# Layer-1 input projections and bias rescheduled within each 16-step body

A Trainium2 kernel in raw Bass, reviewed for correctness before it was run.

## The reference

~~~python
import numpy as np
import jax
import jax.numpy as jnp
def _softmax(x, axis=-1):
    return jax.nn.softmax(x, axis=axis)
def _gelu(x):
    return jax.nn.gelu(x, approximate=True)
def _silu(x):
    return jax.nn.silu(x)
def _sigmoid(x):
    return jax.nn.sigmoid(x)
def _layernorm(x, axis=-1, eps=1e-05):
    m = jnp.mean(x, axis=axis, keepdims=True)
    v = jnp.var(x, axis=axis, keepdims=True)
    return (x - m) / jnp.sqrt(v + eps)
def _scatter_add(tgt, idx, src, axis=0):
    return tgt.at[idx].add(src)
def _segment_sum(src, seg, n):
    return jax.ops.segment_sum(src, seg, n)
kernel_name = 'mk_cond_resid_d2_seqx_r8_c2f0b0'
def setup_inputs(seed: int=0):
    np.random.seed(seed)
    _w = jnp.asarray
    def _rec_inputs():
        import jax
        import jax.numpy as jnp
        _rk = jax.random.key(seed)
        x = -0.000125 + 0.9999 * jax.random.normal(jax.random.fold_in(_rk, 1), (32, 128, 128), jnp.float32)
        _lenS = 128 - jax.random.randint(jax.random.fold_in(_rk, 7), (32,), 0, max(1, 128 // 4) + 1, jnp.int32)
        _lenS2 = 128 - jax.random.randint(jax.random.fold_in(_rk, 8), (32,), 0, max(1, 128 // 4) + 1, jnp.int32)
        cond_1024 = -0.00493535 + 1.00056 * jax.random.normal(jax.random.fold_in(_rk, 11), (32, 128), jnp.float32)
        return (x, cond_1024)
    x, cond_1024 = _rec_inputs()
    def _L0_cond_setup():
        import jax, jax.numpy as jnp
        import numpy as np
        import math
        N, T, D, H = (64, 64, 128, 128)
        key = jax.random.key(seed)
        k1, k2, k3, k4 = jax.random.split(key, 4)
        x = jax.random.normal(k1, (N, T, D), dtype=jnp.float32)
        h0 = jax.random.normal(k2, (N, H), dtype=jnp.float32)
        Wx = jax.random.normal(k3, (D, 4 * H), dtype=jnp.float32) / math.sqrt(D)
        Wh = jax.random.normal(k4, (H, 4 * H), dtype=jnp.float32) / math.sqrt(H)
        b = jnp.zeros((4 * H,), dtype=jnp.float32)
        return {'x': x, 'h0': h0, 'Wx': Wx, 'Wh': Wh, 'b': b}
    _L0_cond_all = _L0_cond_setup()
    _L0_cond_in = {k: v for k, v in _L0_cond_all.items() if k in ('Wx', 'Wh', 'b')}
    del _L0_cond_all
    def _L1_cond_setup():
        import jax, jax.numpy as jnp
        from jax import lax
        import numpy as np
        B, T, U = (64, 64, 128)
        key = jax.random.key(seed)
        k1, k2, k3 = jax.random.split(key, 3)
        x = jax.random.normal(k1, (B, T, U), dtype=jnp.float32)
        h0 = jax.random.normal(k2, (B, U), dtype=jnp.float32)
        limit = float(np.sqrt(6.0 / (2 * U + 2 * U)))
        weight = jax.random.uniform(k3, (2 * U, 2 * U), minval=-limit, maxval=limit, dtype=jnp.float32)
        bias = jnp.zeros((2 * U,), dtype=jnp.float32)
        return {'x': x, 'h0': h0, 'weight': weight, 'bias': bias}
    _L1_cond_all = _L1_cond_setup()
    _L1_cond_in = {k: v for k, v in _L1_cond_all.items() if k in ('weight', 'bias')}
    del _L1_cond_all
    return {'x': x, 'cond_1024': cond_1024, 'L0_cond_Wx': _L0_cond_in['Wx'], 'L0_cond_Wh': _L0_cond_in['Wh'], 'L0_cond_b': _L0_cond_in['b'], 'L1_cond_weight': _L1_cond_in['weight'], 'L1_cond_bias': _L1_cond_in['bias']}
def reference(x, cond_1024, L0_cond_Wx, L0_cond_Wh, L0_cond_b, L1_cond_weight, L1_cond_bias):
    import jax
    import jax.numpy as jnp
    def _L0_cond_ref(x, h0, Wx, Wh, b):
        import jax, jax.numpy as jnp
        import numpy as np
        import math
        N, T, D, H = (64, 64, 128, 128)
        Hdim = h0.shape[1]
        xW = jnp.einsum('ntd,dg->ntg', x, Wx) + b
        def step(carry, xw_t):
            prev_h, prev_c = carry
            a = xw_t + prev_h @ Wh
            i = jax.nn.sigmoid(a[:, :Hdim])
            f = jax.nn.sigmoid(a[:, Hdim:2 * Hdim])
            o = jax.nn.sigmoid(a[:, 2 * Hdim:3 * Hdim])
            g = jnp.tanh(a[:, 3 * Hdim:])
            next_c = f * prev_c + i * g
            next_h = o * jnp.tanh(next_c)
            return ((next_h, next_c), next_h)
        c0 = jnp.zeros_like(h0)
        _, hs = jax.lax.scan(step, (h0, c0), jnp.swapaxes(xW, 0, 1))
        return jnp.swapaxes(hs, 0, 1)
    def _L1_cond_ref(x, h0, weight, bias):
        import jax, jax.numpy as jnp
        from jax import lax
        import numpy as np
        B, T, U = (64, 64, 128)
        units = h0.shape[-1]
        def step(h, xt):
            cell_inputs = jnp.concatenate([xt, h], axis=-1)
            m = cell_inputs @ weight + bias
            g_act = m[:, :units]
            c_act = m[:, units:]
            c = jnp.tanh(c_act)
            g = jax.nn.sigmoid(g_act + 1.0)
            h_new = g * h + (1.0 - g) * c
            return (h_new, h_new)
        xs = jnp.swapaxes(x, 0, 1)
        _, ys = lax.scan(step, h0, xs)
        return jnp.swapaxes(ys, 0, 1)
    x = x + _L0_cond_ref(x, cond_1024, L0_cond_Wx, L0_cond_Wh, L0_cond_b)
    x = x + _L1_cond_ref(x, cond_1024, L1_cond_weight, L1_cond_bias)
    return x
_drawn_inputs = setup_inputs
def setup_inputs(seed=0):
    import zlib
    import numpy as np
    out = dict(_drawn_inputs(seed))
    spreads = {'L0_cond_b': (0.0, 0.1), 'L1_cond_bias': (0.0, 0.1)}
    factors = {}
    for name, (base, spread) in spreads.items():
        noise = np.random.default_rng([zlib.crc32(name.encode()), seed]).standard_normal(out[name].shape)
        drawn = base * np.exp(spread * noise) if base else spread * noise
        out[name] = jnp.asarray(drawn.astype(out[name].dtype))
    for name, factor in factors.items():
        out[name] = (out[name] * factor).astype(out[name].dtype)
    return out
~~~

## The kernel before

This version passed the check below.

~~~python
import concourse.bass as bass
from concourse import mybir
from contextlib import ExitStack
F32 = mybir.dt.float32
F16 = mybir.dt.float16
BF16 = mybir.dt.bfloat16
ALU = mybir.AluOpType
ACT = mybir.ActivationFunctionType
P = 128
N = 32
T = 128
GS = 8
HS = 4
HALVES = T // HS
BODY = 16
SLOTS = BODY // HS
CHUNKS = SLOTS + 2
RING = 8
PARTS = 4
QUADRANT = 32
ONE_ROW = 3 * QUADRANT
GATE_F, GATE_I, GATE_G, GATE_O = range(4)
NG = 4
BEGIN = (1, 3, 5, 7)
EARLY_GATES = (GATE_G, GATE_O, GATE_I)
LIFT = 64.0
FP16_MAX = 65504.0
WARM = 13
def two_layer_recurrence(nc, xt, early_in, wh, w_forget, b, w1, out_t):
    xt_h = xt.rearrange("d (g c) -> g d c", g=HALVES)
    out_h = out_t.rearrange("d (g c) -> g d c", g=HALVES)
    ctx = ExitStack()
    with ctx:
        def sb(name, shape, dt=F32):
            return ctx.enter_context(nc.sbuf_tensor(name, shape, dt))
        def bank(name):
            return ctx.enter_context(nc.psum_tensor(name, [P, 512], F32))
        def sem(name):
            return ctx.enter_context(nc.semaphore(name))
        early = sb("early", [P, N + 3 * P + CHUNKS * HS * N])
        condT, xT = early[:, 3 * P:3 * P + N], early[:, 3 * P + N:]
        wx_s = {q: early[:, at * P:(at + 1) * P] for at, q in enumerate(EARLY_GATES)}
        w_f = sb("w_f", [P, 2 * P])
        wh_raw = sb("wh_raw", [P, 3 * P])
        wh_rest = sb("wh_rest", [P, 3 * P])
        wh_third = sb("wh_third", [P, 3 * P], BF16)
        wh_scaled = sb("wh_scaled", [P, 3 * P])
        wh_fp16 = sb("wh_fp16", [P, 3 * P], F16)
        w1_raw = sb("w1_raw", [P, 2, 2 * P])
        w1x_gate = sb("w1x_gate", [P, P])
        w1x_scaled = sb("w1x_scaled", [P, 2 * P])
        w1x_rest = sb("w1x_rest", [P, 2 * P])
        w1x_third = sb("w1x_third", [P, 2 * P], BF16)
        w1x_fp16 = sb("w1x_fp16", [P, 2 * P], F16)
        w1h_scaled = sb("w1h_scaled", [P, 2 * P])
        bias_rows = sb("bias_rows", [NG + 2, P])
        bias_rest = sb("bias_rest", [NG + 2, P])
        bias_lhs = sb("bias_lhs", [P, P], BF16)
        pick_sum = sb("pick_sum", [P, NG + 2])
        pick = sb("pick", [P, NG + 2], BF16)
        ident = sb("ident", [P, P])
        blank = sb("blank", [P, SLOTS])
        cond_half = sb("cond_half", [P, N])
        hT = sb("hT", [P, RING, N])
        h_high = sb("h_high", [P, PARTS, N], F16)
        h_low = sb("h_low", [P, PARTS, N], F16)
        scan_add = sb("scan_add", [P, N, 2])
        cell_kept = sb("cell_kept", [P, N])
        out_gate = sb("out_gate", [P, N])
        acts1 = sb("acts1", [P, 3, RING, N])
        pair1 = sb("pair1", [P, 2, N])
        x1T = sb("x1T", [P, RING, N])
        outT = sb("outT", [P, SLOTS, HS * N])
        last = sb("last", [P, 4, N])
        gate_banks = [bank(f"gate_{name}") for name in "figo"]
        cell_bank, act_bank = bank("cell_bank"), bank("act_bank")
        cell = cell_bank[:, 0:2 * N].rearrange("p (n two) -> p n two", two=2)
        tanh_c = act_bank[:, 0:N]
        spare = GS * N
        forget = gate_banks[GATE_F][:, spare:spare + N]
        scan_mul = act_bank[:, N:3 * N].rearrange("p (n two) -> p n two", two=2)
        a1 = [bank(f"a1_{i}") for i in range(2)]
        last_candidate = gate_banks[GATE_G][:, 0:N]
        x_in = [sem(f"x_in{i}") for i in range(CHUNKS)]
        ahead_used = sem("ahead_used")
        w_f_in, wh_in, w1x_in, w1h_in = sem("w_f_in"), sem("wh_in"), sem("w1x_in"), sem("w1h_in")
        b_in = sem("b_in")
        out_free = [sem(f"out_free{i}") for i in range(SLOTS)]
        ident_zero, ident_ready = sem("ident_zero"), sem("ident_ready")
        pick_step, pick_ready, bias_ready = sem("pick_step"), sem("pick_ready"), sem("bias_ready")
        zeros_ready = sem("zeros_ready")
        wh_split, wh_scaled_ready, fp16_ready = sem("wh_split"), sem("wh_scaled_ready"), sem("fp16_ready")
        half_ready = sem("half_ready")
        w1_gate_ready, w1_scaled, w1_split = [sem(f"w1_{n}") for n in ("gate_ready", "scaled", "split")]
        f_summed, i_summed, g_summed, o_summed = [sem(f"{n}_summed") for n in "figo"]
        o_ready = sem("o_ready")
        f_ready, tanh_c_ready, cell_ready = sem("f_ready"), sem("tanh_c_ready"), sem("cell_ready")
        scan_in_ready = sem("scan_in_ready")
        high_ready, h_ready, low_ready = sem("high_ready"), sem("h_ready"), sem("low_ready")
        a1_summed, acts1_ready = sem("a1_summed"), sem("acts1_ready")
        pair1_ready = sem("pair1_ready")
        u_ready = sem("u_ready")
        x1_ready, out_ready = sem("x1_ready"), sem("out_ready")
        last_step, last_half = sem("last_step"), sem("last_half")
        block = ctx.enter_context(nc.Block())
        def upper(ap):
            return ap.bitcast(BF16).rearrange("p (n two) -> p n two", two=2)[:, :, 1]
        def parts_of(scaled, rest, third, q):
            columns = slice(q * P, (q + 1) * P)
            return upper(scaled[:, columns]), upper(rest[:, columns]), third[:, columns]
        def u_of(j):
            return acts1[:, 1, j % RING, :]
        def gate_step(q, j):
            k = (j - BEGIN[q]) % GS
            return gate_banks[q][:, k * N:(k + 1) * N]
        def a1_step(j):
            o = (j + HS) % GS * 2 * N
            return a1[(j + HS) // GS % 2][:, o:o + 2 * N]
        def schedule(body):
            for s0 in range(0, T, BODY):
                body(s0, s0 == 0, s0 == T - BODY)
        @block.gpsimd
        def _(pool):
            nc.gpsimd.memset(ident[:, :], 0.0).then_inc(ident_zero, 1)
            pool.wait_ge(ident_zero, 1)
            nc.gpsimd.affine_select(out=ident[:, :], in_=ident[:, :], compare_op=ALU.not_equal, fill=1.0,
                                    base=0, pattern=[[-1, P]], channel_multiplier=1).then_inc(ident_ready, 1)
            pool.wait_ge(x_in[0], 16)
            nc.gpsimd.tensor_scalar(cond_half[:, :], condT[:, :], 0.5, None, ALU.mult).then_inc(half_ready, 1)
            nc.gpsimd.tensor_scalar(u_of(RING - 1), condT[:, :], 2.0, None, ALU.mult).then_inc(u_ready, 1)
            pool.wait_ge(wh_split, 4)
            for q in range(2):
                columns = slice(q * P, (q + 1) * P)
                pool.wait_ge(w1_scaled, q + 1)
                nc.gpsimd.tensor_tensor(w1x_rest[:, columns], w1x_scaled[:, columns], upper(w1x_scaled[:, columns]),
                                        ALU.subtract).then_inc(w1_split, 1)
            pool.wait_ge(w1_split, 2)
            pool.wait_ge(fp16_ready, 2)
            nc.gpsimd.tensor_tensor(w1x_third[:, :], w1x_rest[:, :], upper(w1x_rest[:, :]),
                                    ALU.subtract).then_inc(w1_split, 1)
        @block.sync
        def _(sp):
            def load_x(h, chunk):
                sp.dma_start(xT[:, chunk * HS * N:(chunk + 1) * HS * N], xt_h[h]).then_inc(x_in[chunk], 16)
            def store(h, slot):
                sp.wait_ge(out_ready, h + 1)
                sp.dma_start(out_h[h], outT[:, slot, :]).then_inc(out_free[slot], 16)
            sp.dma_start(early[:, 0:3 * P + N + HS * N], early_in).then_inc(x_in[0], 16)
            load_x(1, 1)
            sp.dma_start(w1_raw[:, 0, :], w1[:, 0:2 * P]).then_inc(w1x_in, 16)
            sp.dma_start(w_f[:, :], w_forget).then_inc(w_f_in, 16)
            sp.dma_start(w1_raw[:, 1, :], w1[:, 2 * P:4 * P]).then_inc(w1h_in, 16)
            load_x(2, 2)
            load_x(3, 3)
            for ahead in range(2):
                load_x(SLOTS + ahead, SLOTS + ahead)
            def body(b, load, load_ahead, last=False):
                for c in range(SLOTS):
                    h = SLOTS * b + c
                    if load_ahead and c == SLOTS - 1:
                        sp.wait_ge(ahead_used, b + 1)
                        for ahead in range(2):
                            load_x(SLOTS * (b + 2) + ahead, SLOTS + ahead)
                    if load:
                        sp.wait_ge(x1_ready, h + 1)
                        load_x(h + SLOTS, c)
                    if last and c == SLOTS - 1:
                        o = (HS - 1) * N
                        sp.wait_ge(out_ready, HALVES)
                        sp.dma_start(out_h[h][:, 0:o], outT[:, c, 0:o]).then_inc(last_half, 16)
                        sp.wait_ge(out_ready, HALVES + 1)
                        sp.dma_start(out_h[h][:, o:], outT[:, c, o:]).then_inc(out_free[c], 16)
                    else:
                        store(h, c)
            body(0, True, True)
            with sp.Fori(1, T // BODY - 2) as b_reg:
                body(b_reg, True, True)
            body(T // BODY - 2, True, False)
            body(T // BODY - 1, False, False, True)
            for slot in range(SLOTS):
                sp.wait_ge(out_free[slot], 16 * (1 + HALVES // SLOTS))
            sp.wait_ge(last_half, 16)
        @block.tensor
        def _(pe):
            def project0(q, first, steps, begins=True):
                k = (first - BEGIN[q]) % GS
                weights = w_f[:, 0:P] if q == GATE_F else wx_s[q]
                return nc.tensor.matmul(gate_banks[q][:, k * N:(k + steps) * N], weights,
                                        xT[:, first * N:(first + steps) * N], start=begins, stop=False,
                                        skip_group_check=True)
            def bias0(q, first, steps=GS, begins=False):
                k = (first - BEGIN[q]) % GS
                nc.tensor.matmul(gate_banks[q][:, k * N:(k + steps) * N], bias_lhs[:, :],
                                 pick[:, q:q + 1].to_broadcast([P, steps * N]),
                                 start=begins, stop=False, skip_group_check=True)
            def half1(first):
                o = (first + HS) % GS * 2 * N
                return a1[(first + HS) // GS % 2][:, o:o + HS * 2 * N].rearrange("p (t g n) -> p t g n", t=HS, g=2)
            def project1(q, first, begins=False):
                weights = w1x_gate[:, :] if q == 0 else w1_raw[:, 0, P:2 * P]
                nc.tensor.matmul(half1(first)[:, :, q, :], weights,
                                 xT[:, first * N:(first + HS) * N].rearrange("p (t n) -> p t n", t=HS),
                                 start=begins, stop=False, skip_group_check=True)
            def bias1(first, begins=False):
                nc.tensor.matmul(half1(first), bias_lhs[:, :],
                                 pick[:, NG:NG + 2].unsqueeze(1).unsqueeze(3).to_broadcast([P, HS, 2, N]),
                                 start=begins, stop=False, skip_group_check=True)
            def first_state(q, done):
                nc.tensor.matmul(gate_step(q, 0), wh_raw[:, (q - 1) * P:q * P], condT,
                                 start=False, stop=True, skip_group_check=True).then_inc(done, 1)
            def forget_sum(j):
                nc.tensor.matmul(gate_step(GATE_F, j), w_f[:, P:2 * P],
                                 hT[:, (j - 1) % RING, :], start=False, stop=True,
                                 skip_group_check=True).then_inc(f_summed, 1)
            def high(q, j):
                for weights in parts_of(wh_scaled, wh_rest, wh_third, q - 1):
                    nc.tensor.matmul(gate_step(q, j), weights, h_high[:, (j - 1) % PARTS, :],
                                     start=False, stop=False, skip_group_check=True)
            def low(q, j, done):
                nc.tensor.matmul(gate_step(q, j), wh_fp16[:, (q - 1) * P:q * P], h_low[:, (j - 1) % PARTS, :],
                                 start=False, stop=True, skip_group_check=True).then_inc(done, 1)
            def layer1_input(j):
                for q in range(2):
                    to = a1_step(j)[:, q * N:(q + 1) * N]
                    for weights in parts_of(w1x_scaled, w1x_rest, w1x_third, q):
                        nc.tensor.matmul(to, weights, h_high[:, j % PARTS, :],
                                         start=False, stop=False, skip_group_check=True)
                    mm = nc.tensor.matmul(to, w1x_fp16[:, q * P:(q + 1) * P], h_low[:, j % PARTS, :],
                                          start=False, stop=False, skip_group_check=True)
                return mm
            def layer1_first():
                pe.wait_ge(half_ready, 1)
                pe.wait_ge(w1h_in, 16)
                for q, state in ((0, cond_half[:, :]), (1, condT)):
                    nc.tensor.matmul(a1_step(0)[:, q * N:(q + 1) * N], w1_raw[:, 1, q * P:(q + 1) * P],
                                     state, start=q == 0, stop=False, skip_group_check=True)
            def input_whole(j, gate, candidate):
                for to, weights in ((candidate, w1_raw[:, 0, P:2 * P]), (gate, w1x_gate[:, :])):
                    mm = nc.tensor.matmul(to, weights, hT[:, j % RING, :], start=False, stop=False,
                                          skip_group_check=True)
                return mm
            def layer1_whole(r, j):
                if r == 1:
                    pe.wait_ge(w1_scaled, 3)
                pe.wait_ge(u_ready, r + 1)
                for q in range(2):
                    mm = nc.tensor.matmul(a1_step(j)[:, q * N:(q + 1) * N], w1h_scaled[:, q * P:(q + 1) * P],
                                          u_of(j - 1), start=False, stop=True, skip_group_check=True)
                mm.then_inc(a1_summed, 1)
            def layer1_last(j):
                pe.wait_ge(scan_in_ready, 2 * T - 1)
                nc.tensor.matmul(last_candidate, w1_raw[:, 0, P:2 * P], xT[:, j * N:(j + 1) * N],
                                 start=True, stop=False, skip_group_check=True)
                nc.tensor.matmul(last_candidate, bias_lhs[:, :], pick[:, NG + 1:NG + 2].to_broadcast([P, N]),
                                 start=False, stop=False, skip_group_check=True)
                pe.wait_ge(acts1_ready, T - 1)
                pe.wait_ge(h_ready, T)
                sums = ((1, last_candidate), (0, a1_step(j)[:, 0:N]))
                input_whole(j, sums[1][1], last_candidate)
                pe.wait_ge(u_ready, T)
                for q, to in sums:
                    nc.tensor.matmul(to, w1h_scaled[:, q * P:(q + 1) * P], u_of(j - 1),
                                     start=False, stop=True, skip_group_check=True).then_inc(a1_summed, 1)
            ones = nc.const_aps.tensor(1.0, [P, 1], BF16)
            def warm(times, to=a1[1][:, 0:2 * P], begins=True):
                for _ in range(times):
                    nc.tensor.matmul(to, ones.to_broadcast([P, P]),
                                     ones.to_broadcast([P, 2 * P]), start=begins, stop=True,
                                     skip_group_check=True)
            warm(WARM)
            pe.wait_ge(x_in[0], 16)
            project0(GATE_I, 0, 3)
            project0(GATE_O, 0, HS)
            pe.wait_ge(x_in[1], 16)
            project0(GATE_G, 0, 5)
            pe.wait_ge(pick_ready, 1)
            pe.wait_ge(bias_ready, 1)
            bias0(GATE_G, 0, 5)
            bias0(GATE_I, 0, 3)
            pe.wait_ge(wh_in, 16)
            first_state(GATE_G, g_summed)
            first_state(GATE_I, i_summed)
            bias0(GATE_O, 0, 7)
            first_state(GATE_O, o_summed)
            pe.wait_ge(w_f_in, 16)
            def body(s0, first, last):
                for j in range(BODY):
                    s, m, k = s0 + j, j // GS, j % GS
                    r, l = s - 1, (j - 1) % BODY
                    opens, ends, next1 = first and m == 0, last and m == 1, (m + 1) * GS
                    if not (first and j == 0):
                        pe.wait_ge(h_ready, s)
                        forget_sum(j)
                        if first and j == 1:
                            pe.wait_ge(wh_split, 3)
                        pe.wait_ge(high_ready, s)
                        high(GATE_G, j)
                        if first and j == 1:
                            pe.wait_ge(fp16_ready, 1)
                        pe.wait_ge(low_ready, s)
                        low(GATE_G, j, g_summed)
                        high(GATE_I, j)
                        low(GATE_I, j, i_summed)
                        if first and j == 1:
                            pe.wait_ge(wh_split, 4)
                        high(GATE_O, j)
                        low(GATE_O, j, o_summed)
                        if first and j == 1:
                            pe.wait_ge(w1x_in, 16)
                            project1(1, 0)
                            pe.wait_ge(w1_gate_ready, 1)
                            project1(0, 0)
                            bias1(0)
                            pe.wait_ge(w1_split, 3)
                            pe.wait_ge(fp16_ready, 2)
                            layer1_input(l).then_inc(a1_summed, 1)
                        else:
                            pe.wait_ge(acts1_ready, s - 1)
                            layer1_input(l)
                            if k == 6 and opens:
                                project1(0, next1)
                            elif k == 6 and not ends:
                                bias1(next1 + HS)
                            if k == 7 and opens:
                                project1(1, next1)
                            elif k == 7 and not ends:
                                project1(1, next1 + HS)
                            if first and k == 0 and m == 1:
                                bias1(GS)
                            layer1_whole(r, l)
                    a, b = j + 1, j + HS
                    a_steps, b_steps = (max(min(HS, BODY - t), 0) if ends else HS for t in (a, b))
                    if k == 0:
                        if m == 0:
                            pe.wait_ge(x_in[0], s0 + 16)
                            pe.wait_ge(x_in[1], s0 + 16)
                        if not (first and j == 0):
                            pe.wait_ge(scan_in_ready, 2 * s + 1)
                        project0(GATE_F, a, a_steps)
                    if k == 1 and not opens:
                        if not ends:
                            pe.wait_ge(x_in[2 if m == 0 else 4], s0 + 16)
                        pe.wait_ge(scan_in_ready, 2 * s + 1)
                        project0(GATE_F, b, b_steps, False)
                    if k == 2:
                        pe.wait_ge(scan_in_ready, 2 * s + 1)
                        project0(GATE_I, a, a_steps)
                    if k == 3:
                        if not ends:
                            pe.wait_ge(x_in[3 if m == 0 else 5], s0 + 16)
                        if not opens:
                            pe.wait_ge(scan_in_ready, 2 * s + 1)
                            project0(GATE_I, b, b_steps, False)
                    if k == 4:
                        pe.wait_ge(scan_in_ready, 2 * s + 1)
                        project0(GATE_G, a, a_steps)
                    if k == 5 and opens:
                        pe.wait_ge(scan_in_ready, 2 * s + 1)
                        project0(GATE_I, b - 2, HS, False)
                    elif k == 5 and not ends:
                        pe.wait_ge(scan_in_ready, 2 * s + 1)
                        project0(GATE_G, b, b_steps, False)
                    bias_steps = BODY - a if ends else GS
                    if k == 6:
                        pe.wait_ge(o_ready, s + 1)
                        bias0(GATE_O, a, bias_steps, True)
                    if k == 6:
                        project0(GATE_O, a, a_steps, False)
                    if k == 7 and not ends:
                        pe.wait_ge(o_ready, s + 1)
                        mm = project0(GATE_O, b, b_steps, False)
                        if m == 1:
                            mm.then_inc(ahead_used, 1)
                    if k in (0, 2, 4):
                        bias0((GATE_F, GATE_I, GATE_G)[k // 2], a, bias_steps)
                    if opens:
                        if k == 0:
                            layer1_first()
                        if k == 2:
                            pe.wait_ge(x_in[2], 16)
                            project0(GATE_F, b - 1, HS, False)
                        if k == 3:
                            pe.wait_ge(o_ready, s + 1)
                            project0(GATE_O, HS, 3, False)
                        if k in (3, 4):
                            project1(k - 3, HS, k == 3)
                        if k == 4:
                            bias1(HS)
                        if k == 5:
                            project0(GATE_G, b, b_steps, False)
                    elif first and k in (0, 2):
                        project1(k // 2, GS + HS, k == 0)
                    elif k == 2 and not ends:
                        bias1(next1)
                    elif first and k == 4:
                        bias1(GS + HS)
                        bias1(next1)
                    elif k in (1, 3, 5) and not ends:
                        project1(int(k == 3), next1 + k // 5 * HS, k == 5)
                    if ends and k in (1, 3):
                        warm(2, a1[0][:, 2 * P:4 * P], False)
                    if ends and k > 4:
                        warm({5: 3, 6: 1, 7: 4}[k])
            schedule(body)
            layer1_last(BODY - 1)
        @block.scalar
        def _(act):
            act.dma_start(bias_rows[:, :], b).then_inc(b_in, 16)
            act.dma_start(wh_raw[:, :], wh).then_inc(wh_in, 16)
            act.wait_ge(zeros_ready, 1)
            nc.scalar.activation(blank[:, 0:1], blank[:, 0:1], ACT.Sigmoid)
            act.wait_ge(wh_in, 16)
            for columns in (slice(0, 2 * P), slice(2 * P, 3 * P)):
                nc.scalar.activation(wh_scaled[:, columns], wh_raw[:, columns], ACT.Copy,
                                     scale=1.0 / LIFT).then_inc(wh_scaled_ready, 1)
            def scale_input(q):
                return nc.scalar.activation(w1x_scaled[:, q * P:(q + 1) * P], w1_raw[:, 0, q * P:(q + 1) * P],
                                            ACT.Copy, scale=0.5 * (q + 1) / LIFT)
            def scale_state(q):
                return nc.scalar.activation(w1h_scaled[:, q * P:(q + 1) * P], w1_raw[:, 1, q * P:(q + 1) * P],
                                            ACT.Copy, scale=0.25 * (q + 1))
            def gate(out, q, j, func):
                return nc.scalar.activation(out, gate_step(q, j), func)
            def gates(s, j, first):
                if not first:
                    act.wait_ge(f_summed, s)
                    gate(forget, GATE_F, j, ACT.Sigmoid).then_inc(f_ready, 1)
                act.wait_ge(g_summed, s + 1)
                gate(scan_add[:, :, 0], GATE_G, j, ACT.Tanh)
                act.wait_ge(i_summed, s + 1)
                gate(scan_mul[:, :, 1], GATE_I, j, ACT.Sigmoid).then_inc(scan_in_ready, 1)
                if first:
                    act.wait_ge(w1x_in, 16)
                    scale_input(0).then_inc(w1_scaled, 1)
                act.wait_ge(o_summed, s + 1)
                gate(out_gate[:, :], GATE_O, j, ACT.Sigmoid).then_inc(o_ready, 1)
                if first:
                    scale_input(1).then_inc(w1_scaled, 1)
            def state(s):
                act.wait_ge(cell_ready, s + 1)
                nc.scalar.activation(tanh_c[:, :], cell[:, :, 1], ACT.Tanh).then_inc(tanh_c_ready, 1)
                if s < T - 1:
                    nc.scalar.activation(cell_kept[:, :], cell[:, :, 1], ACT.Copy)
            def layer1(r, j):
                i = (j - 1) % RING
                act.wait_ge(a1_summed, r + 1)
                nc.scalar.activation(acts1[:, 0:3:2, i, :], a1_step(j).rearrange("p (g n) -> p g n", g=2),
                                     ACT.Tanh).then_inc(acts1_ready, 1)
            def body(s0, first, last):
                for j in range(BODY):
                    s = s0 + j
                    gates(s, j, first and j == 0)
                    state(s)
                    if first and j == 0:
                        nc.scalar.activation(w1x_gate[:, :], w1_raw[:, 0, 0:P], ACT.Copy,
                                             scale=0.5).then_inc(w1_gate_ready, 1)
                        act.wait_ge(w1h_in, 16)
                        scale_state(0)
                        scale_state(1).then_inc(w1_scaled, 1)
                    if not (first and j == 0):
                        layer1(s - 1, (j - 1) % BODY)
            def layer1_last(j):
                i = (j - 1) % RING
                act.wait_ge(a1_summed, T)
                nc.scalar.activation(acts1[:, 2, i, :], last_candidate, ACT.Tanh).then_inc(acts1_ready, 1)
                act.wait_ge(a1_summed, T + 1)
                nc.scalar.activation(acts1[:, 0, i, :], a1_step(j)[:, 0:N], ACT.Tanh).then_inc(acts1_ready, 1)
            schedule(body)
            layer1_last(BODY - 1)
        @block.vector
        def _(dve):
            steps = [0]
            def then(ins):
                steps[0] += 1
                ins.then_inc(pick_step, 1)
                dve.wait_ge(pick_step, steps[0])
            for slot in range(SLOTS):
                nc.vector.memset(blank[:, slot:slot + 1], 0.0).then_inc(out_free[slot], 16)
            nc.vector.memset(scan_mul.rearrange("p n two -> p (n two)"), 0.0)
            nc.vector.memset(scan_add[:, :, :].rearrange("p n two -> p (n two)"), 0.0).then_inc(zeros_ready, 1)
            then(nc.vector.memset(bias_lhs[:, :], 0.0))
            nc.vector.memset(bias_lhs[ONE_ROW:P, :], 1.0)
            dve.wait_ge(ident_ready, 1)
            then(nc.vector.tensor_tensor(pick_sum[:, :], ident[:, 0:NG + 2], ident[:, QUADRANT:QUADRANT + NG + 2],
                                         ALU.add))
            then(nc.vector.tensor_tensor(pick_sum[:, :], pick_sum[:, :],
                                         ident[:, 2 * QUADRANT:2 * QUADRANT + NG + 2], ALU.add))
            then(nc.vector.tensor_tensor(pick_sum[:, NG:NG + 1], pick_sum[:, NG:NG + 1],
                                         ident[:, ONE_ROW:ONE_ROW + 1], ALU.add))
            nc.vector.tensor_copy(pick[:, 0:NG], pick_sum[:, 0:NG])
            nc.vector.tensor_scalar(pick[:, NG:NG + 1], pick_sum[:, NG:NG + 1], 0.5, None, ALU.mult)
            nc.vector.tensor_copy(pick[:, NG + 1:NG + 2], pick_sum[:, NG + 1:NG + 2]).then_inc(pick_ready, 1)
            dve.wait_ge(b_in, 16)
            then(nc.vector.tensor_tensor(bias_rest[:, :], bias_rows[:, :], upper(bias_rows[:, :]), ALU.subtract))
            nc.vector.tensor_tensor(bias_lhs[0:NG + 2, :], bias_rest[:, :], upper(bias_rest[:, :]), ALU.subtract)
            nc.vector.tensor_copy(bias_lhs[QUADRANT:QUADRANT + NG + 2, :], upper(bias_rest[:, :]))
            nc.vector.tensor_copy(bias_lhs[2 * QUADRANT:2 * QUADRANT + NG + 2, :],
                                  upper(bias_rows[:, :])).then_inc(bias_ready, 1)
            split = (slice(0, 2 * P), slice(2 * P, 3 * P))
            for turn, columns in enumerate(split):
                dve.wait_ge(wh_scaled_ready, turn + 1)
                nc.vector.tensor_tensor(wh_rest[:, columns], wh_scaled[:, columns], upper(wh_scaled[:, columns]),
                                        ALU.subtract).then_inc(wh_split, 1)
            for turn, columns in enumerate(split):
                dve.wait_ge(wh_split, turn + 1)
                nc.vector.tensor_tensor(wh_third[:, columns], wh_rest[:, columns], upper(wh_rest[:, columns]),
                                        ALU.subtract).then_inc(wh_split, 1)
            def to_fp16(out, scaled):
                nc.vector.tensor_scalar(out, scaled, FP16_MAX, -FP16_MAX, ALU.min, ALU.max).then_inc(fp16_ready, 1)
            def keep(s):
                dve.wait_ge(f_ready, s)
                nc.vector.tensor_tensor(scan_add[:, :, 1], forget, cell_kept[:, :],
                                        ALU.mult).then_inc(scan_in_ready, 1)
            def scan(s):
                dve.wait_ge(scan_in_ready, 2 * s + 1)
                nc.vector.tensor_tensor_scan(cell[:, :, :].rearrange("p n two -> p (n two)"),
                                             scan_mul.rearrange("p n two -> p (n two)"),
                                             scan_add[:, :, :].rearrange("p n two -> p (n two)"),
                                             0.0, ALU.mult, ALU.add).then_inc(cell_ready, 1)
            def hidden(s, j):
                dve.wait_ge(tanh_c_ready, s + 1)
                nc.vector.tensor_tensor(hT[:, j % RING, :], out_gate[:, :], tanh_c[:, :], ALU.mult).then_inc(h_ready, 1)
                if s == T - 1:
                    return
                nc.vector.scalar_tensor_tensor(out=h_high[:, j % PARTS, :], in0=out_gate[:, :], scalar=LIFT,
                                               in1=tanh_c[:, :], op0=ALU.mult, op1=ALU.mult).then_inc(high_ready, 1)
            def hidden_low(s, j):
                dve.wait_ge(high_ready, s + 1)
                nc.vector.scalar_tensor_tensor(out=h_low[:, j % PARTS, :], in0=hT[:, j % RING, :], scalar=LIFT,
                                               in1=h_high[:, j % PARTS, :], op0=ALU.mult,
                                               op1=ALU.subtract).then_inc(low_ready, 1)
            def layer1_pair(r, j):
                i = (j - 1) % RING
                dve.wait_ge(acts1_ready, r + 1)
                nc.vector.scalar_tensor_tensor(out=pair1[:, 0, :], in0=acts1[:, 0, i, :], scalar=1.0,
                                               in1=acts1[:, 1, i, :], op0=ALU.add, op1=ALU.mult)
                nc.vector.scalar_tensor_tensor(out=pair1[:, 1, :], in0=acts1[:, 0, i, :], scalar=1.0,
                                               in1=acts1[:, 2, i, :], op0=ALU.subtract,
                                               op1=ALU.mult).then_inc(pair1_ready, 1)
            def layer1_state(r, j):
                dve.wait_ge(pair1_ready, r + 1)
                nc.vector.scalar_tensor_tensor(out=u_of(j), in0=pair1[:, 0, :], scalar=0.5,
                                               in1=pair1[:, 1, :], op0=ALU.mult,
                                               op1=ALU.subtract).then_inc(u_ready, 1)
            def add_layer0(s, j, x_count):
                i, slot = j % RING, j // HS
                dve.wait_ge(h_ready, s + HS)
                dve.wait_ge(x_in[slot], x_count)
                nc.vector.tensor_tensor(x1T[:, i:i + HS, :].rearrange("p t n -> p (t n)"),
                                        hT[:, i:i + HS, :].rearrange("p t n -> p (t n)"),
                                        xT[:, j * N:(j + HS) * N], ALU.add).then_inc(x1_ready, 1)
            def add_layer1(j, steps, free):
                i, slot, o = j % RING, j // HS, j % HS * N
                if o == 0:
                    dve.wait_ge(out_free[slot], free)
                done = nc.vector.scalar_tensor_tensor(
                    out=outT[:, slot, o:o + steps * N],
                    in0=acts1[:, 1, i:i + steps, :].rearrange("p t n -> p (t n)"), scalar=0.5,
                    in1=x1T[:, i:i + steps, :].rearrange("p t n -> p (t n)"), op0=ALU.mult, op1=ALU.add)
                if steps == HS:
                    done.then_inc(out_ready, 1)
                return done
            def last_result(j):
                i = (j - 1) % RING
                z, u, c = [acts1[:, a, i, :] for a in range(3)]
                x1_u, x1_u_c, toward, step = [last[:, a, :] for a in range(4)]
                dve.wait_ge(x1_ready, HALVES)
                nc.vector.scalar_tensor_tensor(out=x1_u, in0=u, scalar=0.25, in1=x1T[:, j % RING, :],
                                               op0=ALU.mult, op1=ALU.add).then_inc(last_step, 1)
                add_layer1(BODY - HS, HS - 1, T).then_inc(out_ready, 1)
                dve.wait_ge(acts1_ready, T)
                dve.wait_ge(last_step, 1)
                nc.vector.scalar_tensor_tensor(out=toward, in0=u, scalar=0.5, in1=c,
                                               op0=ALU.mult, op1=ALU.subtract).then_inc(last_step, 1)
                nc.vector.scalar_tensor_tensor(out=x1_u_c, in0=c, scalar=0.5, in1=x1_u,
                                               op0=ALU.mult, op1=ALU.add).then_inc(last_step, 1)
                dve.wait_ge(acts1_ready, T + 1)
                dve.wait_ge(last_step, 2)
                nc.vector.scalar_tensor_tensor(out=step, in0=z, scalar=0.5, in1=toward,
                                               op0=ALU.mult, op1=ALU.mult).then_inc(last_step, 1)
                dve.wait_ge(last_step, 4)
                nc.vector.tensor_tensor(outT[:, SLOTS - 1, (HS - 1) * N:], x1_u_c, step,
                                        ALU.add).then_inc(out_ready, 1)
            def body(s0, first):
                for j in range(BODY):
                    s = s0 + j
                    l0, l1 = [(j - back) % BODY for back in (1, 2)]
                    layer1_runs = not (first and j < 2)
                    if not (first and j == 0):
                        hidden(s - 1, l0)
                        hidden_low(s - 1, l0)
                    if first and j == 1:
                        dve.wait_ge(w1_scaled, 2)
                        to_fp16(w1x_fp16[:, :], w1x_scaled[:, :])
                    if layer1_runs:
                        layer1_pair(s - 2, l1)
                        layer1_state(s - 2, l1)
                    if not (first and j == 0):
                        keep(s)
                    scan(s)
                    if first and j == 0:
                        to_fp16(wh_fp16[:, :], wh_scaled[:, :])
                    if j % HS == 0 and s:
                        add_layer0(s - HS, (j - HS) % BODY, s0 + 16 if j else s0)
                    if j % HS == 2 and s > HS:
                        dve.wait_ge(u_ready, s)
                        add_layer1((j - HS - 2) % BODY, HS, s0 + 16 if j > HS else s0)
            for s0 in range(0, T, BODY):
                body(s0, s0 == 0)
            hidden(T - 1, BODY - 1)
            layer1_pair(T - 2, BODY - 2)
            layer1_state(T - 2, BODY - 2)
            add_layer0(T - HS, BODY - HS, T)
            last_result(BODY - 1)
_INS = ["x", "early", "L0_cond_Wh", "forget", "biases", "L1_cond_weight"]
def kernel(**inputs):
    import numpy as _np
    import concourse.bacc as _bacc
    from concourse import mybir as _mybir
    from concourse.bass_utils import run_bass_kernel_spmd as _run
    nc = _bacc.Bacc("TRN2", target_bir_lowering=False, num_devices=1)
    x = _np.asarray(inputs["x"])
    n, t, d = x.shape
    def _by_gate(w):
        w = _np.asarray(w)
        return _np.concatenate([w[:, q * d:(q + 1) * d] for q in (1, 0, 3, 2)], axis=1)
    xt = x.transpose(2, 1, 0).reshape(d, t * n)
    wx, wh = _by_gate(inputs["L0_cond_Wx"]), _by_gate(inputs["L0_cond_Wh"])
    laid = {
        "x": xt,
        "early": _np.concatenate([wx[:, q * d:(q + 1) * d] for q in EARLY_GATES]
                                 + [_np.asarray(inputs["cond_1024"]).T, xt[:, :HS * n]], axis=1),
        "L0_cond_Wh": wh[:, d:],
        "forget": _np.concatenate([wx[:, :d], wh[:, :d]], axis=1),
        "biases": _np.concatenate([_by_gate(_np.asarray(inputs["L0_cond_b"]).reshape(1, -1)).reshape(NG, d),
                                   _np.asarray(inputs["L1_cond_bias"]).reshape(2, d)]),
        "L1_cond_weight": _np.asarray(inputs["L1_cond_weight"]).reshape(2, d, 2 * d).transpose(1, 0, 2).reshape(d, 4 * d),
    }
    arrays, args = {}, []
    for name in _INS:
        a = _np.ascontiguousarray(laid[name])
        arrays[f"in_{name}_dram"] = a
        args.append(nc.dram_tensor(f"in_{name}_dram", a.shape, _mybir.dt.from_np(a.dtype), kind="ExternalInput").ap())
    out = nc.dram_tensor("out_0_dram", (d, t * n), F32, kind="ExternalOutput").ap()
    two_layer_recurrence(nc, *args, out)
    r = _run(nc, [arrays], core_ids=[0])
    return _np.ascontiguousarray(r.results[0]["out_0_dram"].reshape(d, t, n).transpose(2, 1, 0))
~~~

## The change

The layer-1 pre-activations live in two PSUM banks, each holding two four-step halves that need an x projection for the gate, one for the candidate, and a bias. The change gives every body after the opening a single rhythm. A bank is opened and its lower half filled at k = 1, 2, 3 of each eight-step group, and its upper half is filled at k = 5, 6, 7. This removes some of the special cases of the first body's second group, no longer projects layer-1 inputs from chunk 5, and replaces some warm-up matmuls near the end with real work.

~~~diff
--- before.py
+++ after.py
@@ -316,16 +316,14 @@
                             layer1_input(l).then_inc(a1_summed, 1)
                         else:
                             pe.wait_ge(acts1_ready, s - 1)
                             layer1_input(l)
-                            if k == 6 and opens:
+                            if k == (6 if opens else 5) and not ends:
                                 project1(0, next1)
                             elif k == 6 and not ends:
-                                bias1(next1 + HS)
-                            if k == 7 and opens:
+                                bias1(next1)
+                            if k == 7 and not ends:
                                 project1(1, next1)
-                            elif k == 7 and not ends:
-                                project1(1, next1 + HS)
                             if first and k == 0 and m == 1:
                                 bias1(GS)
                             layer1_whole(r, l)
                     a, b = j + 1, j + HS
@@ -387,19 +385,12 @@
                         if k == 4:
                             bias1(HS)
                         if k == 5:
                             project0(GATE_G, b, b_steps, False)
-                    elif first and k in (0, 2):
-                        project1(k // 2, GS + HS, k == 0)
-                    elif k == 2 and not ends:
-                        bias1(next1)
-                    elif first and k == 4:
-                        bias1(GS + HS)
-                        bias1(next1)
-                    elif k in (1, 3, 5) and not ends:
-                        project1(int(k == 3), next1 + k // 5 * HS, k == 5)
-                    if ends and k in (1, 3):
-                        warm(2, a1[0][:, 2 * P:4 * P], False)
+                    elif k in (1, 3):
+                        project1(k // 3, m * GS + HS, k == 1)
+                    elif k == 2:
+                        bias1(m * GS + HS)
                     if ends and k > 4:
                         warm({5: 3, 6: 1, 7: 4}[k])
             schedule(body)
             layer1_last(BODY - 1)
~~~

## The check

The check is the build for the chip, then a run in the instruction-level simulator with its race detector on. The run must end, and the outputs must be finite and agree with the reference within bounds. The ways it can end:

A. it passes
B. a data race: two accesses to the same memory (SBUF, PSUM or DRAM) that nothing orders, a PSUM bank conflict among them
C. a semaphore race: a wait that different increments can meet, or an increment or clear that is not ordered with a wait and can change what the wait sees
D. deadlock or hang: instructions wait on each other for ever, whether the build finds the cycle, the simulator stops, or the run times out
E. NaN or inf turns up in an output or on the way
F. wrong values: finite, but they differ from the reference by more than the check allows
G. a read of memory that was never written or still holds another tile's data, or an access out of bounds
H. the build refuses the kernel: no space, an operand or instruction that the hardware rules do not allow, or a check of the builder such as low-precision accumulation
I. the chip stops the program with an error

## The review, before the run

**Coverage of the halves (least trusted).** `half1` maps first=0 to the upper half of bank 0 and 4 to the lower half of bank 1. It maps 8 to the upper half of bank 1, 12 to the lower half of bank 0, and 16 to the upper half of bank 0 for the next body. Each half needs `project1(0)`, `project1(1)` and `bias1` exactly once.
- Body 0: half 0 at j=1 (special branch). Half 4 at j=3,4 under `opens`. Half 8 at j=6,7, with `bias1(GS)` at j=8. Half 12 at j=9,10,11. Half 16 at j=13,14,15.
- Middle bodies: half 4 at j=1,2,3; half 8 at j=5,6,7; half 12 at j=9,10,11; half 16 at j=13,14,15.
- Last body: half 4 at j=1–3, half 8 at j=5–7, half 12 at j=9–11 (`elif k in (1, 3)` rightly has no `not ends`), and no half 16.

At `opens` and k=6, `if k == (6 if opens else 5)` takes `project1(0, 8)`, so the `elif` does not add a second bias. The first layer-1 matmul for step l comes at j=l+1: 4 at j=5, 8 at j=9, 12 at j=13, 16 at the next body's j=1. Each half is complete by then.

**Bank opening.** `begins=k == 1` clears the written bits of a whole bank.
- At j=1 it clears bank 1, whose last use was step 11 of the previous body. `pe.wait_ge(acts1_ready, s - 1)` has already covered every earlier step up to 15.
- At j=9 it clears bank 0, whose steps 0–3 are covered by eight completed activations in the body.
- No half under accumulation loses its bits. The upper half of bank 1 is filled from j=5, after the j=1 clear. The upper half of bank 0 is filled from j=13, after the j=9 clear. The first write overwrites and the rest add.

**PE against ScalarE on one bank.** ScalarE may read `a1_step(l)` from `layer1_whole` at j until the `acts1_ready` wait at j+1. Writes in the tail of the loop fall in that window.
- j=1–3 write bank 1 while l=0–2 is in bank 0.
- j=9–11 write bank 0 while l=8–10 is in bank 1.
- The k=5,6,7 calls sit between the wait and `layer1_whole`, when no activation read is outstanding.
- The remaining `warm` calls at j=13–15 write bank 1 while l=12–14 is in bank 0.

**xT arrivals.**
- Half 4 now reads chunk 1. `pe.wait_ge(x_in[1], s0 + 16)` at j=0 precedes it.
- Chunk 2 is awaited at j=1 (j=2 in body 0) and used from j=5 (j=6 in body 0).
- Chunk 3 is awaited at j=3 and used from j=9.
- Chunk 4 is awaited at j=9 and used at j=13 and 15.
- In the last body, chunks 2 and 3 are awaited while m=0, so the `not ends` guards do not skip them.

**xT reuse.**
- Chunk 1 is reloaded only after `x1_ready` from `add_layer0` at j=8. That follows PE's step-8 sums for `GATE_F`, `GATE_G` and `GATE_I`, and the new reads are at j=1 and 3. `project0(GATE_O, 7)` at j=6 already read that chunk later.
- Chunk 2 is last read by `project1` at j=7 and released at j=12. Chunk 3 is last read by `project1` at j=11 and released at the next j=0.
- Chunk 4 is read at j=15 by `project1(1, 16)`. That stands before the `project0(GATE_O, b, ...)` carrying `ahead_used`, and matmuls complete in program order, as the Trainium skill's page on TensorE states.

**Semaphores and deadlock.** No wait or increment was added or removed. `ahead_used` still gets 7 increments against waits up to 6.

**End of the run.** `layer1_last` needs the gate half of `a1_step(15)`, which is in half 12 and filled at j=9–11. The removed warm-up wrote columns that nothing reads.

**Numerics and build.** The values and shapes of each matmul's operands are the same. Only the fp32 accumulation order moves, and `k // 3` gives q=0 and q=1 at k=1 and 3.

Chances: A 94, B 2, C 0.5, D 0.5, E 0.5, F 1.5, G 0.5, H 0.3, I 0.2.
Forecast: A.

## The result

The version passed the check.

## An earlier try

An earlier version of this change failed with a data race:

~~~text
PsumBankConflict: PSUM bank conflict (core 0): Activation READ(a1_0) and the earlier PE WRITE(a1_0) both use PSUM bank 6, partitions 0-31, and nothing orders them: the earlier instruction is PE instruction #356 and engine Activation is only synchronized with PE instructions through #354. Two engines may not access one 2048-byte PSUM bank within the same 32-partition quadrant at the same time, reads included and whether or not their bytes overlap (here partitions 0-127 on PE and 0-127 on Activation): the bank is one single-ported RAM per partition and the hardware does not arbitrate. On trn2 the NEFF runs to completion and NRT reports TRAINIUM_NC_ERROR_TYPE_PSUM_COLLISION (NRT_EXEC_COMPLETED_WITH_ERR, code 1004), a colliding read can return corrupted data and a colliding Activation or DVE write is mostly dropped; measured for every pairing of a PE write, an Activation read or write and a DVE read or write in one block, clean across quadrants and across banks. Order the two with a semaphore wait, or put them on different banks. (neuron-cc's scheduler fences such pairs, in a pass concourse does not run; Tile serializes the accesses to each PSUM bank.)
[cut]
~~~

From that version to this one:

~~~diff
--- before.py
+++ after.py
@@ -317,7 +317,7 @@
                         else:
                             pe.wait_ge(acts1_ready, s - 1)
                             layer1_input(l)
-                            if k == 6 and opens:
+                            if k == (6 if opens else 5) and not ends:
                                 project1(0, next1)
                             elif k == 6 and not ends:
                                 bias1(next1)
@@ -390,8 +390,6 @@
                         project1(k // 3, m * GS + HS, k == 1)
                     elif k == 2:
                         bias1(m * GS + HS)
-                    elif k == 5 and not ends:
-                        project1(0, next1)
                     if ends and k > 4:
                         warm({5: 3, 6: 1, 7: 4}[k])
             schedule(body)
~~~

## Which parts matter

Each of these was run through the same check:

- the change without its part at lines 320 to 327 (from `if k == 6 and opens:`) of the kernel before: gave wrong values ("output 0 (32, 128, 128): relative error 1.823e-01 (under 2e-2 is asked for); farthest at (28, 121, 81): -1.1812818050384521 for -0.04148024320602417")
- the change without its part at lines 391 to 401 (from `elif first and k in (0, 2):`) of the kernel before: gave wrong values ("output 0 (32, 128, 128): relative error 1.964e-01 (under 2e-2 is asked for); farthest at (2, 62, 105): -0.5067781209945679 for 0.6364076137542725")

## Why

Two things have to hold. Each four-step half of `a1` must receive its gate projection, its candidate projection and its bias exactly once. PE must also stay out of a bank while ScalarE may be reading it.

**PE against ScalarE.** The earlier try settles this place. It issued `project1(0, next1)` at k = 5 in the tail of the trip, after `layer1_whole(r, l)` had incremented `a1_summed`. From then on ScalarE may run `layer1`, which reads `a1_step(l)` with l = j - 1.

At j = 13, l is 12. Its bank index is (12 + 4) // 8 % 2 = 0, and the target half 16 gives (16 + 4) // 8 % 2 = 0 as well. The tool reported a bank conflict on `a1_0`, which fits this trip. At j = 5 of later bodies the same call would meet l = 4 in bank 1. In the first group of body 0 the `opens` branch is taken instead of that tail call, and `project1(0, 8)` runs one trip later, at k = 6, above `layer1_whole`.

The passing version moves the call above `layer1_whole`, under `if k == (6 if opens else 5) and not ends:`. There `pe.wait_ge(acts1_ready, s - 1)` has covered every activation up to step s - 2. The activation of step s - 1 cannot start before `layer1_whole` increments `a1_summed`. The writes at k = 5, 6 and 7 therefore meet no outstanding read, although they share a bank with the step being summed.

The tail calls at k = 1, 2 and 3 need no such move. At j = 1 to 3 they write bank 1 while l = 0 to 2 lies in bank 0. At j = 9 to 11 they write bank 0 while l = 8 to 10 lies in bank 1.

**Exactly one fill per half.** The two runs with a part left out decide this.
- With the old upper block and the new tail, k = 6 and 7 in groups that neither open nor end write the bias and candidate projection of `next1 + HS`. The next group's `k == 1` opening then clears the written bits of that work. Halves 16 and, from the second body on, 8 receive no projection and no bias.
- The farthest element of that run is at time index 121 = 112 + 9, inside half 8 of the last body.
- With the new upper block and the old tail, half 16 is filled by the tail at j = 9, 11 and 12 in body 0 (j = 9, 10 and 11 in middle bodies) and again at j = 13, 14 and 15. From the second body on half 8 is filled twice, while halves 4 and 12 lack their candidate projection and bias.
- The farthest element of that run is at time index 62 = 48 + 14, inside half 12 of a middle body.

Both runs gave finite wrong values and no race. The two parts of the change are one schedule, and neither works alone.

**Opening a bank.** `project1(k // 3, m * GS + HS, k == 1)` starts a bank before its upper half is filled at k = 5 to 7. In body 0, bank 1 is opened at j = 3 by `project1(k - 3, HS, k == 3)` instead. A start flag placed on a k = 5 call would clear the bits of the lower half, and its partial sums would be overwritten (not run).

**Input chunks.** Half 16 reads chunk 4 at j = 13 and 15. The second read precedes the `project0(GATE_O, b, ...)` that carries `ahead_used`, so the reload waits for it.

**Not settled.** No run isolates the removed warm-up matmuls, the start flag or the `not ends` guards. No run shows whether the new order is faster.

## On a chip

This version was run only in the simulator. The Trainium skill's page on PSUM gives measured trn2 behaviour that matches what the schedule needs: a first matmul clears the written bits of the whole 2 KiB bank on the quadrants it writes, and PE and ScalarE accesses to one bank and quadrant at the same time collide. How removing the warm-up matmuls affects the speed of the last body is not shown by anything here.

## The review in hindsight

The forecast was right. The step that decided it was "The k=5,6,7 calls sit between the wait and `layer1_whole`, when no activation read is outstanding." The earlier try failed on exactly that point, with the k = 5 call on the other side of `layer1_whole`. The half-by-half coverage list was the second deciding step, and both runs with a part left out failed in values there.

There are small gaps, among them these two. The bank list leaves out `bias1(GS)` at j = 8 of body 0. It writes bank 1 while l = 7 is also in bank 1, since (7 + 4) // 8 % 2 = 1, and it is safe because it too stands between the `acts1_ready` wait and `layer1_whole`. The paragraph on opening speaks only of `begins=k == 1`, although in body 0 the `opens` branch opens bank 1 at j = 3 through `k == 3`. Neither gap changes the result.

## What to carry to other kernels

When matmuls are moved within a software-pipelined trip, note which side of the increment that releases the reader they land on. Compare the bank they write with the bank being read from that point: accesses to other columns of the same bank and quadrant can still collide. When the fill schedule of an accumulator is shifted, list for each region every contribution over the first, middle and last bodies, and require each exactly once. In the two runs here, missing and doubled contributions gave finite wrong values and no race report.
